# A change to a kernel

A Trainium2 kernel in raw Bass. Each change is traced through the code before it is run; then its result is given, and at the end why.

## The inputs

From the reference program:

~~~python
kernel_name = 'mk_conv_preact_d2_conv_nhwc128_1a0757'
~~~

The reference program's inputs, by name, type and shape:

~~~text
x: float32 [16, 128, 128, 128]
L0_conv_w_qkv: float32 [128, 384]
L0_conv_w_out: float32 [128, 128]
L0_conv_b_out: float32 [128]
L0_conv_g_ln: float32 [1, 1, 1, 128]
L0_conv_b_ln: float32 [1, 1, 1, 128]
L1_conv_A_kernel: float32 [128, 7, 7]
L1_conv_B_kernel: float32 [128, 7, 7]
L1_conv_gate_A_kernel: float32 [128, 7, 7]
L1_conv_gate_B_kernel: float32 [128, 7, 7]
L1_conv_W_out: float32 [128, 128]
L1_conv_b_out: float32 [128]
~~~

## The kernel

This version passes the check below. Parts that the changes do not touch are left out, as marked.

~~~python
from contextlib import ExitStack
import numpy as np
import concourse.bass as bass
from concourse import mybir
F32 = mybir.dt.float32
BF16 = mybir.dt.bfloat16
ALU = mybir.AluOpType
ACT = mybir.ActivationFunctionType
AX = mybir.AxisListType
P = 128
IMGS, HT, WD, C = 16, 128, 128, 128
N = HT * WD
HEADS, DH = 4, 32
GROUP = 4
GN_EPS, LN_EPS, H_EPS = 1e-5, 1e-5, 1e-6
KS = 7
TAPS = KS * KS
STEPS = 8
EXP_MAX = 30.0
A_FREE = 1.0 - 0.5 ** STEPS
TPC = 8
CT = TPC * P
NCH = N // CT
ROWS_CH = CT // WD
BR, BC_ = 16, 8
NP_, NQ = HT // BR, WD // BC_
PADL = 3
QUADS = [(0, 0, 0, 0), (0, 1, 0, 2), (1, 0, 10, 0), (1, 1, 10, 2)]
CB = 4
NBLK = C // CB
GCH = 16
NGRP = C // GCH
BPG = GCH // CB
WCOL = 4 * (BC_ + BC_ - 2)
NCOL = 4 * BC_
NROW = 6
NARROW_J = NROW * BC_
NARROW_K = 64 + NARROW_J
# ... lines 39 to 48 left out
def build(nc, x, w_qkv, w_out0, b_out0, g_ln, b_ln, kB, kGB, kA, kGA, w_out1, b_out1,
          ident_d, group_d, head_d, sel_d, out):
    x1_d = nc.dram_tensor("x1_rows", (IMGS, HT, WD, C), F32).ap()
    x1s_d = nc.dram_tensor("x1_by_block_row", (IMGS, BR, WD, NP_, C), F32).ap()
    x1e_d = nc.dram_tensor("x1_first_column", (IMGS, BR, BC_, NP_, C), F32).ap()
    wide_d = nc.dram_tensor("toeplitz_wide", (NBLK, P, BR * CB * WCOL), BF16).ap()
    narrow_d = nc.dram_tensor("toeplitz_narrow", (NBLK, NARROW_K, NROW * CB * NCOL), BF16).ap()
    corner_d = nc.dram_tensor("corner_factors", (IMGS, C, TAPS), F32).ap()
    norm_d = nc.dram_tensor("norm_rows", (IMGS, 2, C), F32).ap()
    with ExitStack() as whole:
# ... lines 59 to 76 stand in the diff
    def then(self, ins):
        ins.then_inc(self.sem, 1)
        self.n += 1
        self.eng.wait_ge(self.sem, self.n)
def setup(nc, kB, kGB, ident_d, group_d, sel_d, b_ln, wide_d, narrow_d, ident, group, bln_col):
    NB = BR * 2 + 6 * 2
    BANKS = 4
    STORED = 16 * BPG * (len(BANDS) + 2)
    with ExitStack() as ctx:
        sb = lambda n, s, d=F32: ctx.enter_context(nc.sbuf_tensor(n, s, d))
        ps = lambda n, s, d=F32: ctx.enter_context(nc.psum_tensor(n, s, d))
        sem = lambda n: ctx.enter_context(nc.semaphore(n))
# ... lines 89 to 94 left out
        psT = [ps(f"psT{k}", [P, 512]) for k in range(BANKS)]
        s_const = sem("a_const")
# ... lines 97 to 101 left out
        block = ctx.enter_context(nc.Block())
# ... lines 103 to 105 left out
        def evac(eng_copy, j, k, half):
            q, dp, dq, r, c0 = rows[j]
            ns = BC_ - c0
            src = psT[k][:, 0:ns * 4 * GCH].rearrange("p (s m c) -> p c m s", m=4, c=GCH)
            if q < 2:
                dst = wtab[half][:, r, :, q * 32:q * 32 + 4 * ns].rearrange("p c (m s) -> p c m s", m=4)
            else:
                dst = ntab[half][:, q - 2, r - (BR - NROW)].rearrange("p c (m s) -> p c m s", m=4)[:, :, :, c0:]
            return eng_copy(dst, src)
        @block.sync
        def _(sp):
            sp.wait_ge(s_dve, 1)
            for dst, src in ((ident[:], ident_d), (group[:], group_d), (self32[:], sel_d),
                             (taps[0:TAPS, 0, :], kB), (taps[0:TAPS, 1, :], kGB), (bln_col[:], b_ln)):
                sp.dma_start(dst, src).then_inc(s_const, 16)
            with sp.Fori(0, NGRP // 2) as it:
                for half in range(2):
                    for k in range(BANKS):
                        sp.wait_ge(s_tfree[k], it * (2 * NB // BANKS) + (half + 1) * (NB // BANKS))
                    for b in range(BPG):
                        blk = it * (2 * BPG) + half * BPG + b
                        cs = slice(b * CB, (b + 1) * CB)
                        for g, (lo, hi) in enumerate(BANDS):
                            ps_ = slice(g * 32, (g + 1) * 32)
                            sp.dma_start(wide_d[blk, ps_, lo * CB * WCOL:hi * CB * WCOL].rearrange(
                                "p (r e) -> p r e", r=hi - lo),
                                wtab[half][ps_, lo:hi, cs, :].rearrange("p r c e -> p r (c e)")
                            ).then_inc(s_tstored[half], 16)
                        for z, (lo, n) in enumerate(((0, 64), (64, NARROW_J))):
                            sp.dma_start(narrow_d[blk, lo:lo + n].rearrange("p (r e) -> p r e", r=NROW),
                                         ntab[half][0:n, z, :, cs, :].rearrange("p r c e -> p r (c e)")
                                         ).then_inc(s_tstored[half], 16)
            for half in range(2):
                sp.wait_ge(s_tstored[half], STORED * NGRP // 2)
        @block.tensor
        def _(pe):
            pe.wait_ge(s_ready, 1)
            with pe.Fori(0, NGRP) as g:
                for j, (q, dp, dq, r, c0) in enumerate(rows):
                    k = j % BANKS
                    pe.wait_ge(s_tfree[k], g * (NB // BANKS) + j // BANKS)
                    i0 = 21 - (r + 6 - BR * dp)
                    for s in range(c0, BC_):
                        j0 = 13 - (s + 6 - BC_ * dq)
                        mm = nc.tensor.matmul(
                            psT[k][:, (s - c0) * 4 * GCH:(s - c0 + 1) * 4 * GCH],
                            sel[:, j0, i0:i0 + BR, :].rearrange("t i j -> t (i j)"), tap_hl[:, :, bass.ds(g * GCH, GCH)],
                            start=True, stop=True)
                    mm.then_inc(s_trow, 1)
        @block.scalar
        def _(act):
            with act.Fori(0, NGRP // 2) as it:
                for half in range(2):
                    for j in range(1, NB, 2):
                        act.wait_ge(s_trow, it * (2 * NB) + half * NB + j + 1)
                        if j == 1:
                            act.wait_ge(s_tstored[half], it * STORED)
                        evac(nc.scalar.copy, j, j % BANKS, half).then_inc(s_tfree[j % BANKS], 1)
        @block.vector
        def _(dve):
            t = Tally(dve, s_dve)
            t.then(nc.vector.memset(taps[:], 0.0))
            dve.wait_ge(s_const, 16 * NCONST)
            for j0 in range(14):
                t.then(nc.vector.tensor_copy(sel[:, j0], self32[:].rearrange("t (a b) -> t a b", b=ZJ)[:, :, j0:j0 + BC_]))
            t.then(nc.vector.tensor_scalar(taps[:, 0, :], taps[:, 0, :], 0.5, None, ALU.mult))
            t.then(nc.vector.tensor_copy(tap_hl[:, 0:2, :], taps[:]))
            for half in range(2):
                t.then(nc.vector.memset(ntab[half][:].rearrange("p q r c e -> p (q r c e)"), 0.0))
            nc.vector.tensor_tensor(tap_hl[:, 2:4, :], taps[:], tap_hl[:, 0:2, :],
                                    ALU.subtract).then_inc(s_ready, 1)
            with dve.Fori(0, NGRP // 2) as it:
                for half in range(2):
                    for j in range(0, NB, 2):
                        dve.wait_ge(s_trow, it * (2 * NB) + half * NB + j + 1)
                        if j == 0:
                            dve.wait_ge(s_tstored[half], it * STORED)
                        evac(nc.vector.tensor_copy, j, j % BANKS, half).then_inc(s_tfree[j % BANKS], 1)
def norm_scale(nc, dve, t, psG, stat, var, s_stat):
    t.then(nc.vector.tensor_copy(stat[:].rearrange("p a b -> p (a b)"), psG[:, 0:2 * IMGS]))
    t.then(nc.vector.tensor_tensor(var[:], stat[:, 0, :], stat[:, 0, :], ALU.mult))
    ins = nc.vector.tensor_tensor(var[:], stat[:, 1, :], var[:], ALU.subtract)
    ins.then_inc(s_stat, 1)
    dve.wait_ge(s_stat, 1)
    nc.vector.tensor_scalar(var[:], var[:], 0.0, GN_EPS, ALU.max, ALU.add).then_inc(s_stat, 1)
    dve.wait_ge(s_stat, 2)
def layer0(nc, x, w_qkv, w_out0, b_out0, g_ln, head_d, x1_d, x1s_d, x1e_d, ident, group, sums2):
# ... lines 193 to 196 left out
    with ExitStack() as ctx:
        sb = lambda n, s, d=F32: ctx.enter_context(nc.sbuf_tensor(n, s, d))
        ps = lambda n, s, d=F32: ctx.enter_context(nc.psum_tensor(n, s, d))
        sem = lambda n: ctx.enter_context(nc.semaphore(n))
# ... lines 201 to 249 left out
        psO = ps("psProj", [P, CT])
        psC = ps("psCtx", [P, 512])
        psG = ps("psGram", [P, 512])
        s_const = sem("b_const")
# ... lines 254 to 264 left out
        s_st = sem("b_stat_steps")
# ... lines 266 to 302 left out
        block = ctx.enter_context(nc.Block())
# ... lines 304 to 543 left out
        def _(dve):
# ... lines 545 to 604 left out
            def add_up(n, gb):
# ... lines 606 to 611 left out
                nc.vector.scalar_tensor_tensor(acc[:], acc[:], corr[:, m:m + 1], psC[:, 0:C],
                                               ALU.mult, ALU.add).then_inc(acc_done, 1)
            def mean_context(img, gb):
# ... lines 615 to 617 left out
                nc.vector.tensor_scalar(accn[:], acc[:], rk[:], None, ALU.mult).then_inc(s_m, 1)
# ... lines 619 to 626 left out
            def sum_q(n, gb):
# ... lines 628 to 630 left out
                nc.vector.tensor_reduce(qsum[:, m, :], qv, AX.X, ALU.add).then_inc(s_qsum, 1)
                dve.wait_ge(s_qsum, gb)
                nc.vector.reciprocal(qinv[:, m, :], qsum[:, m, :]).then_inc(s_qinv, 1)
            def centre_q(n, gb):
# ... lines 635 to 641 left out
                nc.vector.tensor_tensor(qv, v, mx, ALU.subtract).then_inc(q_subbed, 1)
            def take_gram(img, gc):
                dve.wait_ge(g_done, gc - 2)
                nc.vector.tensor_copy(gsum[:, 0:1], psG[:, C:W1])
                nc.vector.tensor_tensor(gram[:], psG[:, 0:C], ident[:], ALU.mult).then_inc(s_gram, 1)
                dve.wait_ge(s_gram, img * 2 - 1)
                nc.vector.tensor_reduce(gsum[:, 1:2], gram[:], AX.X, ALU.add).then_inc(s_gram, 1)
                dve.wait_ge(s_gram, img * 2)
                at = slice(img - 1, img) if isinstance(img, int) else bass.ds(img - 1, 1)
                nc.vector.tensor_copy(sums2[:, :, at].squeeze(2), gsum[:]).then_inc(g_taken, 1)
            def image(img, steps):
                for n in range(steps):
# ... lines 654 to 660 left out
                    if n == 1 and image_live(img):
                        dve.wait_ge(s_m, img * 7 + 5)
                        nc.vector.tensor_tensor(ctxT[:], psC[:, 256:384], head[:], ALU.mult).then_inc(s_m, 1)
                    if live(img, gc - 2):
                        scale_rows(n, gc)
                    if n == 1 and image_live(img):
                        dve.wait_ge(s_m, img * 7 + 7)
                        dve.wait_ge(o_ready, img * NCH)
                        nc.vector.tensor_tensor(M[:], psC[:, 384:512], brow[:], ALU.add).then_inc(s_mready, 1)
# ... lines 670 to 688 left out
        def _(pool):
            nc.gpsimd.memset(half[:], -0.5).then_inc(s_fill, 1)
            nc.gpsimd.memset(ceps[:], C * LN_EPS).then_inc(s_fill, 1)
            pool.wait_ge(s_fill, 2)
            def image(img, steps):
                for n in range(steps):
                    ga, gb, gc = indices(img, n)
                    if live(img, gc - 2):
                        pool.wait_ge(s_vsum, gc - 1)
                        nc.gpsimd.tensor_tensor(rstd[:, n % 2, :], vsum[:, n % 2, :], ceps[:], ALU.add
                                                ).then_inc(s_rstd1, 1)
                        pool.wait_ge(s_rstd1, gc - 1)
                        nc.gpsimd.tensor_tensor(rstd[:, n % 2, :], rstd[:, n % 2, :], half[:], ALU.pow
                                                ).then_inc(s_rstd, 1)
                    if n == 0 and image_live(img + 1):
                        pool.wait_ge(s_st, (img + 1) * 5 + 4)
                        nc.gpsimd.tensor_tensor(norm[:, 0:1], var[:], half[:, 0:1], ALU.pow).then_inc(s_pow, 1)
                    if live(img, gc - 2):
                        m, owner = (n - 2) % NCH, img if n >= 2 else img - 1
                        pool.wait_ge(s_y, gc - 1)
                        nc.gpsimd.tensor_tensor(y[:], y[:], grow[:].unsqueeze(1).to_broadcast([P, TPC, C]), ALU.mult
                                                ).then_inc(s_yg, 1)
                        pool.wait_ge(s_yg, gc - 1)
                        pool.wait_ge(s_xc[m % 4], owner * (4 * NCH) + m // 4 * 16 + 16)
                        v = xc[m % 4][:, :, 0:C]
                        nc.gpsimd.tensor_tensor(v, v, y[:], ALU.add).then_inc(s_x1, 1)
                    if live(img, gb - 1):
                        pool.wait_ge(s_qinv, gb)
                        k = (n - 1) % 2
                        qv = q[k][:].rearrange("p t (h d) -> p (t h) d", d=DH)
# ... lines 719 to 743 stand in the diff
        bb = sb("bb", [P, 2])
        half = sb("minus_half2", [P, IMGS])
# ... lines 746 to 753 stand in the diff
        s_pow = sem("c_pow")
# ... lines 755 to 786 stand in the diff
            pool.wait_ge(s_pow, 1)
            pool.wait_ge(s_stat, 2)
            nc.gpsimd.tensor_tensor(scale2[:], var[:], half[:], ALU.pow).then_inc(s_pow, 1)
        @block.tensor
        def _(pe):
            pe.wait_ge(s_sums, 1)
            nc.tensor.matmul(psG[:, 0:2 * IMGS], group[:], stat[:].rearrange("p a b -> p (a b)"),
                             start=True, stop=True).then_inc(s_sums, 1)
# ... lines 795 to 829 stand in the diff
            bln = lambda: bln_col[:]
            t.then(nc.vector.tensor_scalar(cross[:], sums2[:, 0, :], bln(), 2.0, ALU.mult, ALU.mult))
            t.then(nc.vector.tensor_tensor(cross[:], sums2[:, 1, :], cross[:], ALU.add))
            t.then(nc.vector.tensor_scalar(bb[:, 0:1], bln(), float(N), None, ALU.mult))
            t.then(nc.vector.tensor_tensor(bb[:, 1:2], bb[:, 0:1], bln(), ALU.mult))
            t.then(nc.vector.tensor_scalar(stat[:, 0, :], sums2[:, 0, :], bb[:, 0:1], None, ALU.add))
            nc.vector.tensor_scalar(stat[:, 1, :], cross[:], bb[:, 1:2], None, ALU.add).then_inc(s_sums, 1)
            dve.wait_ge(s_sums, 2)
            norm_scale(nc, dve, t, psG, stat, var, s_stat)
            dve.wait_ge(s_pow, 2)
            t.then(nc.vector.tensor_scalar(stat[:, 0, :], stat[:, 0, :], bln(), -1.0, ALU.subtract, ALU.mult))
# ... lines 841 to 876 stand in the diff
    WR, NR, DR, CR = 3, 2, 2, 3
    STG, RES = 3, 4
# ... lines 879 to 884 stand in the diff
        sem = lambda n: ctx.enter_context(nc.semaphore(n))
        xhl = [sb(f"xhl{k}", [P, NBLK, 2, MB, CB], BF16) for k in range(2)]
        down = sb("down", [P, DR, 2, P, CB], BF16)
        wide = sb("wide", [P, WR, BR, CB, WCOL], BF16)
        narrow = sb("narrow", [P, NR, NROW, CB, NCOL], BF16)
        stage = [sb(f"stage{k}", [P, NP_, C]) for k in range(STG)]
        ubuf = sb("ubuf", [P, GCH, OP])
        hT = sb("hT", [C, 2, HS * P])
        res = sb("res", [P, RES, BC_ * C])
# ... lines 894 to 898 left out
        psC = [ps(f"psC{k}", [P, CB, 2, P]) for k in range(CR)]
        psH = ps("psH", [C, HS, P])
        psO = ps("psO", [P, HS * C])
        s_const = sem("d_const")
        s_chain = sem("d_chain")
        s_bias = sem("d_bias")
        s_bias_k = sem("d_bias_k")
# ... lines 906 to 911 stand in the diff
        s_wrap = sem("d_wrap")
        s_down = sem("d_down")
# ... lines 914 to 918 left out
        xh_done = sem("d_xh")
# ... lines 920 to 931 left out
        s_added = sem("d_added")
        block = ctx.enter_context(nc.Block())
# ... lines 934 to 939 stand in the diff
        downs = down[:].rearrange("p k a m e -> p (k a m e)").bitcast(F32).rearrange(
            "p (k a q b w) -> p k a q (b w)", k=DR, a=2, q=NQ, w=CW)
        def words(b):
            return xhl[b][:].rearrange("p k a m e -> p (k a m e)").bitcast(F32).rearrange(
                "p (k a q f) -> p k a q f", a=2, k=NBLK, q=NQ + 1)
        def planes(b):
            return xhl[b][:].rearrange("p k a m e -> p (k a m e)").bitcast(F32).rearrange(
                "p (c f) -> p c f", c=C)[:, :, 0:OP]
        def column(st):
            return st // 2 if st % 2 else NQ // 2 + st // 2
# ... lines 950 to 957 stand in the diff
        def wide_before(blk):
            return blk - WR if blk >= WR else (-2, -1, -3)[blk]
        def stage_before(st):
            return st - STG if st >= STG else (-1, -3, -2)[st]
        def uses(n, ring, k):
            return (n - k + ring - 1) // ring
        def known(count):
            return not isinstance(count, int) or count > 0
# ... lines 966 to 968 left out
        def fixes(t):
# ... lines 970 to 978 stand in the diff
                    sp.wait_ge(conv_ready, count)
                for g in (0, 2, 1, 3):
                    lo, hi = BANDS[g]
                    rows = slice(g * 32, (g + 1) * 32)
                    sp.dma_start(wide[rows, blk % WR, lo:hi].rearrange("p r c e -> p (r c e)"),
                                 wide_d[blk, rows, lo * CB * WCOL:hi * CB * WCOL]).then_inc(s_w[blk % WR], 16)
            def load_narrow(img, blk):
                count = img * NBLK + blk - NR + 1
                if known(count):
                    sp.wait_ge(conv_ready, count)
                sp.dma_start(narrow[0:NARROW_K, blk % NR].rearrange("p r c e -> p (r c e)"), narrow_d[blk]
                             ).then_inc(s_n[blk % NR], 16)
            def load_nrow(n):
                count = n * NST
                if known(count):
                    sp.wait_ge(s_normed, count)
# ... lines 995 to 1008 stand in the diff
                    sp.wait_ge(s_fixed, count)
                sp.dma_start(cor[:], corner_d[oi]).then_inc(s_cor, 16)
            def load_res(oi, r):
                k = r % RES
                count = 16 * (oi * (BR // RES) + r // RES)
                if known(count):
                    sp.wait_ge(s_out[k], count)
                src = x1_d[oi, r:HT:BR].rearrange("p (q s) c -> q p (s c)", s=BC_)
                sp.dma_start(res[:, k, :], src).then_inc(s_res[k], 16)
            def store(oi, r):
                sp.wait_ge(s_added, oi * HR + 2 * r + 2)
                dst = out[oi, r:HT:BR].rearrange("p (q s) c -> q p (s c)", s=BC_)
                sp.dma_start(dst, res[:, r % RES, :]).then_inc(s_out[r % RES], 16)
            def image(img, par, has_conv, has_out, has_stage):
# ... lines 1023 to 1026 left out
                for s in range(SLOTS):
                    blk = s // 2
                    if has_conv and s % 2:
# ... lines 1030 to 1033 left out
                        if blk + NR < NBLK:
                            load_narrow(img, blk + NR)
                        elif has_stage:
                            load_narrow(img + 1, blk + NR - NBLK)
                    if has_out and s >= 12 and s % 3 == 0 and s // 3 - 4 < BR:
                        store(img - 1, s // 3 - 4)
                    if has_out and s >= 4 and s % 3 == 1 and s // 3 - 1 < BR:
# ... lines 1041 to 1058 stand in the diff
            image(IMGS - 1, 1, True, True, False)
            image(IMGS, 0, False, True, False)
            for k in range(RES):
                sp.wait_ge(s_out[k], 16 * IMGS * BR // RES)
        @block.gpsimd
        def _(pool):
            def scale_stage(n, st):
# ... lines 1066 to 1073 stand in the diff
                pool.wait_ge(s_chain, 3)
                pool.wait_ge(s_scaled, scaled)
                count = img * NBLK + blk - DR + 1
                if known(count):
                    pool.wait_ge(conv_ready, count)
                if blk == 0:
                    pool.wait_ge(s_wrap, img + 1)
                    pool.wait_ge(xl_done, img * NST + NST)
                if not isinstance(img, int):
                    pool.sem_inc(s_go, 1)
                src, dst = words(par)[:, blk], downs[:, blk % DR]
# ... lines 1085 to 1089 left out
                nc.gpsimd.tensor_copy(dst[hi, :, :, last:], src[lo, :, 1:NQ + 1, 0:CW]).then_inc(s_down, 1)
# ... lines 1091 to 1104 left out
            for blk in range(DR):
                move_down(0, 0, blk, NST)
            image(0, 0, True, False, True)
            with pool.Fori(0, (IMGS - 2) // 2) as it:
                image(it * 2 + 1, 1, True, True, True)
                image(it * 2 + 2, 0, True, True, True)
# ... lines 1111 to 1116 stand in the diff
            TERMS = ((0, 0), (0, 1), (1, 0))
            def conv_wide(img, par, blk, ci):
                dst = psC[blk % CR][:, ci].rearrange("p v (r s) -> p r v s", s=BC_)
                tab = wide[:, blk % WR, :, ci, :]
# ... lines 1121 to 1129 left out
            def conv_narrow(blk, ci):
                dst = psC[blk % CR][:, ci].rearrange("p v (r s) -> p r v s", s=BC_)[:, BR - NROW:]
# ... lines 1132 to 1136 left out
            def conv_first(img, par, blk):
                if blk == 0:
                    pe.wait_ge(xh_done, img * NST + NST)
                    pe.wait_ge(xl_done, img * NST + NST)
                    pe.wait_ge(s_wrap, img + 1)
                count = img * NBLK + wide_before(blk) + 1
                if known(count):
                    pe.wait_ge(s_prod, count)
                k = blk % WR
                pe.wait_ge(s_w[k], img * (64 * uses(NBLK, WR, k)) + 64 * (blk // WR + 1))
                for ci in range(0, CB, 2):
                    conv_wide(img, par, blk, ci)
            def conv_second(img, par, blk):
                pe.wait_ge(s_n[blk % NR], img * (16 * NBLK // NR) + 16 * (blk // NR + 1))
# ... lines 1151 to 1157 left out
            def turn(oi, par, t):
                if t == 0:
                    pe.wait_ge(h_done, oi * NGRP + NGRP)
                count = oi * HR + t
                if known(count):
                    pe.wait_ge(ht_evac, count)
# ... lines 1164 to 1167 left out
            def project(oi, t):
# ... lines 1169 to 1171 left out
                count = oi * HR + t
                if known(count):
                    pe.wait_ge(s_added, count)
# ... lines 1175 to 1180 left out
            def image(img, par, has_conv, has_out, has_stage):
                for s in range(SLOTS):
# ... lines 1183 to 1186 left out
                    t = row_at(s)
                    if has_out and t >= 2:
# ... lines 1189 to 1194 stand in the diff
                image(it * 2 + 2, 0, True, True, True)
            image(IMGS - 1, 1, True, True, False)
            image(IMGS, 0, False, True, False)
        @block.scalar
        def _(act):
            def high_stage(n, par, st, old):
# ... lines 1201 to 1207 stand in the diff
                nc.scalar.activation(dst, psC[blk % CR][:, :, 1, :], ACT.Tanh, scale=0.5).then_inc(th_done, 1)
            def expo(img, g):
                act.wait_ge(s_expo, img * NGRP + g + 1)
                nc.scalar.activation(uflat, uflat, ACT.Exp).then_inc(s_exp, 1)
            def logarithm(img, g):
                act.wait_ge(s_exp, img * NGRP + g + 1)
                nc.scalar.activation(uflat, uflat, ACT.Ln, bias=1.0).then_inc(s_ln, 1)
            def evacuate(oi, t):
                act.wait_ge(ht_ready, oi * HR + t + 1)
                count = oi * HR + max(t - 1, 0)
                if known(count):
                    act.wait_ge(o_ready, count)
                nc.scalar.activation(hT[:, t % 2, :], psH[:].rearrange("p s m -> p (s m)"), ACT.Copy,
                                     bias=A_FREE * H_EPS, scale=A_FREE).then_inc(ht_evac, 1)
            def image(img, par, has_conv, has_out, has_stage):
                for s in range(SLOTS):
                    blk, g = s // 2, s // 2 // BPG
                    if s % 2:
# ... lines 1226 to 1229 left out
                        if blk == 0 and has_out:
                            expo(img - 1, NGRP - 1)
                    elif blk % BPG == 1:
                        if g and has_conv:
                            logarithm(img, g - 1)
                        if g == 0 and has_out:
# ... lines 1236 to 1245 stand in the diff
                image(it * 2 + 2, 0, True, True, True)
            image(IMGS - 1, 1, True, True, False)
            image(IMGS, 0, False, True, False)
        @block.vector
        def _(dve):
# ... lines 1251 to 1256 left out
            dve.wait_ge(s_const, 48)
            t_.then(nc.vector.tensor_tensor(bias, bias, bl, ALU.add))
            for i in range(3):
                ins = nc.vector.tensor_copy(bias3[:, i, :], bias)
                if i == 2:
                    t_.then(ins)
                else:
                    ins.then_inc(s_bias, 1)
                    dve.wait_ge(s_bias, i + 1)
# ... lines 1266 to 1277 stand in the diff
                v = words(par)
                nc.vector.tensor_copy(v[:, :, :, NQ, :], v[:, :, :, 0, :]).then_inc(s_wrap, 1)
            def product(img, par, blk):
                dve.wait_ge(th_done, img * NBLK + blk + 1)
                tb = planes(par)[:, blk * CB:(blk + 1) * CB]
                nc.vector.scalar_tensor_tensor(tb, tb, 1.0, psC[blk % CR][:, :, 0, :], ALU.add, ALU.mult).then_inc(s_prod, 1)
# ... lines 1284 to 1291 left out
            def fix(oi, t):
# ... lines 1293 to 1297 left out
                v = hT[:, t % 2, :].rearrange("p (s m) -> p s m", m=P)
                at = (NQ - 1) * NP_ + pr if side else pr
# ... lines 1300 to 1305 stand in the diff
                dve.wait_ge(s_res[k], 16 * (oi * (BR // RES)) + 16 * (r // RES + 1))
                part = res[:, k, (t % 2) * HS * C:(t % 2 + 1) * HS * C]
                nc.vector.tensor_tensor(part, psO[:], part, ALU.add).then_inc(s_added, 1)
            def image(img, par, has_conv, has_out, has_stage):
                for s in range(SLOTS):
# ... lines 1311 to 1323 left out
                    if has_out and 0 <= row_at(s - 1) < HR and row_at(s - 1) // 2 in FIX:
                        fix(img - 1, row_at(s - 1))
                    if has_stage and s >= 6 and s % 3 == 0 and s // 3 - 2 < NST:
                        shift_stage(img + 1, s // 3 - 2)
                    if has_stage and s >= 10 and s % 3 == 1 and s // 3 - 3 < NST:
# ... lines 1329 to 1334 stand in the diff
            for st in range(NST):
                shift_stage(0, st)
                low_stage(0, 0, st)
# ... lines 1338 to 1369 left out
~~~

## The check

Each version is built for the chip and then run in the instruction-level simulator with its race detector on. The run must end, and the outputs must be finite and agree with the reference within bounds. A version can fail by a data race, a semaphore race, a deadlock, NaN or inf, wrong values, a read of memory that it has not written, or a refusal by the build. The simulator fills memory that was never written with NaN and refuses most reads of bytes that still belong to an earlier tile.

## Change 1, to the kernel above

~~~diff
--- before.py
+++ after.py
@@ -59,18 +59,19 @@
         def keep(name, shape, dt=F32):
             return whole.enter_context(nc.sbuf_tensor(name, shape, dt))
         ident = keep("ident", [P, P])
+        scale2 = keep("scale2", [P, IMGS])
+        shift2 = keep("shift2", [P, IMGS])
         with ExitStack() as early:
             def hold(name, shape):
                 return early.enter_context(nc.sbuf_tensor(name, shape, F32))
             group = hold("group", [P, P])
             bln_col = hold("bln_col", [P, 1])
-            scale2 = hold("scale2", [P, IMGS])
-            shift2 = hold("shift2", [P, IMGS])
             sums2 = hold("sums2", [P, 2, IMGS])
             setup(nc, kB, kGB, ident_d, group_d, sel_d, b_ln, wide_d, narrow_d, ident, group, bln_col)
             layer0(nc, x, w_qkv, w_out0, b_out0, g_ln, head_d, x1_d, x1s_d, x1e_d, ident, group, sums2)
-            corner_block(nc, kA, kGA, x1_d, norm_d, corner_d, ident, group, bln_col, sums2, scale2, shift2)
-        layer1(nc, w_out1, b_out1, b_ln, x1_d, x1s_d, x1e_d, wide_d, narrow_d, norm_d, corner_d, ident, out)
+            norm_block(nc, norm_d, ident, group, bln_col, sums2, scale2, shift2)
+        layer1(nc, w_out1, b_out1, b_ln, kA, kGA, x1_d, x1s_d, x1e_d, wide_d, narrow_d, norm_d, corner_d, ident,
+               scale2, shift2, out)
 class Tally:
     def __init__(self, eng, sem):
         self.eng, self.sem, self.n = eng, sem, 0
@@ -719,25 +720,11 @@
                         iv = qinv[:, k, :].unsqueeze(2).to_broadcast([P, TPC * HEADS, DH])
                         nc.gpsimd.tensor_tensor(qv, qv, iv, ALU.mult).then_inc(s_qn, 1)
             all_images(pool, image)
-def corner_block(nc, kA, kGA, x1_d, norm_d, corner_d, ident, group, bln_col, sums2, scale2, shift2):
-    HW_ = KS - 1
-    WIN = 2 * HW_ + 1
-    LO, HI = HW_ * WIN, (HW_ + 1) * WIN
-    PIECES = [(0, WD - HW_, HW_), (HW_, 0, KS)]
+def norm_block(nc, norm_d, ident, group, bln_col, sums2, scale2, shift2):
     with ExitStack() as ctx:
         sb = lambda n, s, d=F32: ctx.enter_context(nc.sbuf_tensor(n, s, d))
         ps = lambda n, s, d=F32: ctx.enter_context(nc.psum_tensor(n, s, d))
         sem = lambda n: ctx.enter_context(nc.semaphore(n))
-        tok = sb("tok", [P, 2, 2, C])
-        win = sb("win", [C, WIN, WIN, IMGS])
-        gate = sb("gate", [C, KS, KS, IMGS])
-        a = sb("a", [C, KS, KS, IMGS])
-        cpow = sb("cpow", [C, KS, KS, IMGS])
-        cp1 = sb("cp1", [C, KS, KS, IMGS])
-        corner = sb("corner", [C, KS, KS, IMGS])
-        factors = sb("factors", [C, IMGS, TAPS])
-        ka = sb("ka", [C, TAPS])
-        kga = sb("kga", [C, TAPS])
         stat = sb("stat2", [P, 2, IMGS])
         var = sb("var2", [P, IMGS])
         cross = sb("cross", [P, IMGS])
@@ -746,8 +733,6 @@
         rows = sb("norm_rows_sb", [IMGS, 2, C])
         psG = ps("psG2", [P, 512])
         psR = ps("psR", [P, 2, 128])
-        psT = [ps(f"psTok{k}", [P, 2, P]) for k in range(2)]
-        s_const = sem("c_const")
         s_chain = sem("c_chain")
         s_sums = sem("c_sums")
         s_stat = sem("c_stat")
@@ -755,32 +740,12 @@
         s_norm = sem("c_norm_ready")
         s_rows = sem("c_rows")
         s_rout = sem("c_rows_out")
-        s_factors = sem("c_factors")
-        s_tok = [sem(f"c_tok{k}") for k in range(2)]
-        s_turned = sem("c_turned")
-        s_win = [sem(f"c_win{k}") for k in range(2)]
-        s_gate = sem("c_gate")
-        s_sig = sem("c_sigmoids")
         block = ctx.enter_context(nc.Block())
         @block.sync
         def _(sp):
-            sp.dma_start(ka[:], kA).then_inc(s_const, 16)
-            sp.dma_start(kga[:], kGA).then_inc(s_const, 16)
-            for pair in range(IMGS // 2):
-                for k in range(2):
-                    sp.wait_ge(s_win[k], pair * 4)
-                    im = x1_d[pair * 2 + k]
-                    for a, r, nr in ((0, HT - HW_, HW_), (1, 0, KS)):
-                        at = 0
-                        for _, c0, nj in PIECES:
-                            sp.dma_start(tok[at:at + nr * nj, k, a, :], im[r:r + nr, c0:c0 + nj, :]
-                                         ).then_inc(s_tok[k], 16)
-                            at += nr * nj
             sp.wait_ge(s_rows, 2)
             sp.dma_start(norm_d, rows[:]).then_inc(s_rout, 16)
-            sp.wait_ge(s_factors, 1)
-            sp.dma_start(corner_d.rearrange("i c e -> c i e"), factors[:]).then_inc(s_rout, 16)
-            sp.wait_ge(s_rout, 32)
+            sp.wait_ge(s_rout, 16)
         @block.gpsimd
         def _(pool):
             nc.gpsimd.memset(half[:], -0.5).then_inc(s_pow, 1)
@@ -795,35 +760,6 @@
             pe.wait_ge(s_norm, 1)
             nc.tensor.transpose(psR[0:IMGS, 0, :], scale2[:], ident[:])
             nc.tensor.transpose(psR[0:IMGS, 1, :], shift2[:], ident[:]).then_inc(s_rows, 1)
-            for pair in range(IMGS // 2):
-                for k in range(2):
-                    pe.wait_ge(s_tok[k], pair * 64 + 64)
-                    pe.wait_ge(s_win[k], pair * 4)
-                    nc.tensor.transpose(psT[k][:, 0, 0:LO], tok[0:LO, k, 0, :], ident[0:LO, 0:LO])
-                    nc.tensor.transpose(psT[k][:, 1, 0:HI], tok[0:HI, k, 1, :], ident[0:HI, 0:HI]
-                                        ).then_inc(s_turned, 1)
-        @block.scalar
-        def _(act):
-            act.wait_ge(s_norm, 1)
-            for pair in range(IMGS // 2):
-                for k in range(2):
-                    img = pair * 2 + k
-                    act.wait_ge(s_turned, pair * 2 + k + 1)
-                    for half_, rows_, nr in ((0, slice(0, HW_), HW_), (1, slice(HW_, WIN), KS)):
-                        at = 0
-                        for col, _, ncol in PIECES:
-                            cols = slice(col, col + ncol)
-                            src = psT[k][:, half_, at:at + nr * ncol].rearrange("p (r c) -> p r c", c=ncol)
-                            nc.scalar.activation(win[:, rows_, cols, img], src, ACT.Identity,
-                                                 bias=shift2[:, img:img + 1], scale=scale2[:, img:img + 1]
-                                                 ).then_inc(s_win[k], 1)
-                            at += nr * ncol
-            flat = lambda z: z[:].rearrange("p a b i -> p (a b i)")
-            act.wait_ge(s_gate, TAPS)
-            nc.scalar.activation(flat(gate), flat(gate), ACT.Sigmoid).then_inc(s_sig, 1)
-            act.wait_ge(s_gate, TAPS + 1)
-            nc.scalar.activation(flat(cpow), flat(a), ACT.Sigmoid, scale=-1.0).then_inc(s_sig, 1)
-            nc.scalar.activation(flat(corner), flat(a), ACT.Sigmoid).then_inc(s_sig, 1)
         @block.vector
         def _(dve):
             t = Tally(dve, s_chain)
@@ -841,36 +777,8 @@
             nc.vector.tensor_tensor(shift2[:], stat[:, 0, :], scale2[:], ALU.mult).then_inc(s_norm, 1)
             dve.wait_ge(s_rows, 1)
             nc.vector.tensor_copy(rows[:], psR[0:IMGS, :, :]).then_inc(s_rows, 1)
-            dve.wait_ge(s_const, 32)
-            for k in range(2):
-                dve.wait_ge(s_win[k], 4 * (IMGS // 2))
-            for u in range(KS):
-                for v in range(KS):
-                    i = u * KS + v
-                    src = win[:, HW_ - u:HW_ - u + KS, HW_ - v:HW_ - v + KS, :].rearrange("p a b i -> p a (b i)")
-                    dst = gate[:].rearrange("p a b i -> p a (b i)")
-                    if i == 0:
-                        ins = nc.vector.tensor_scalar(dst, src, kga[:, 0:1], None, ALU.mult)
-                    else:
-                        dve.wait_ge(s_gate, i)
-                        ins = nc.vector.scalar_tensor_tensor(dst, src, kga[:, i:i + 1], dst, ALU.mult, ALU.add)
-                    ins.then_inc(s_gate, 1)
-            f3 = lambda z: z[:].rearrange("p a b i -> p (a b) i")
-            dve.wait_ge(s_sig, 1)
-            nc.vector.tensor_tensor(f3(a), f3(gate), ka[:].unsqueeze(2).to_broadcast([C, TAPS, IMGS]),
-                                    ALU.mult).then_inc(s_gate, 1)
-            dve.wait_ge(s_sig, 3)
-            flat = lambda z: z[:].rearrange("p a b i -> p (a b i)")
-            for i in range(3):
-                t.then(nc.vector.tensor_scalar(flat(cp1), flat(cpow), 1.0, 1.0 if i else 1.0 / A_FREE,
-                                               ALU.add, ALU.mult))
-                if i == 2:
-                    nc.vector.tensor_tensor(factors[:].rearrange("p i e -> p e i"), f3(corner), f3(cp1), ALU.mult
-                                            ).then_inc(s_factors, 1)
-                else:
-                    t.then(nc.vector.tensor_tensor(flat(corner), flat(corner), flat(cp1), ALU.mult))
-                    t.then(nc.vector.tensor_tensor(flat(cpow), flat(cpow), flat(cpow), ALU.mult))
-def layer1(nc, w_out1, b_out1, b_ln, x1_d, x1s_d, x1e_d, wide_d, narrow_d, norm_d, corner_d, ident, out):
+def layer1(nc, w_out1, b_out1, b_ln, kA, kGA, x1_d, x1s_d, x1e_d, wide_d, narrow_d, norm_d, corner_d, ident,
+           scale2, shift2, out):
     MB = (NQ + 1) * NP_
     NST = NQ
     SLOTS = 2 * NBLK
@@ -879,6 +787,12 @@
     HR = 2 * BR
     HS = BC_ // 2
     OP = BR * BC_
+    TOK = 4
+    TAP0 = 6
+    HW_ = KS - 1
+    WIN = 2 * HW_ + 1
+    LO, HI = HW_ * WIN, (HW_ + 1) * WIN
+    PIECES = [(0, WD - HW_, HW_), (HW_, 0, KS)]
     with ExitStack() as ctx:
         sb = lambda n, s, d=F32: ctx.enter_context(nc.sbuf_tensor(n, s, d))
         ps = lambda n, s, d=F32: ctx.enter_context(nc.psum_tensor(n, s, d))
@@ -906,6 +820,16 @@
         s_w = [sem(f"d_wide{k}") for k in range(WR)]
         s_n = [sem(f"d_narrow{k}") for k in range(NR)]
         s_st = [sem(f"d_stage{k}") for k in range(STG)]
+        s_first = [sem(f"d_first_stage{st}") for st in range(NST)]
+        s_taps = sem("d_corner_taps")
+        s_tok = [sem(f"d_token{k}") for k in range(TOK)]
+        s_turned = [sem(f"d_token_turned{k}") for k in range(TOK)]
+        s_win = [sem(f"d_window{k}") for k in range(TOK)]
+        s_gate = sem("d_corner_gate")
+        s_sig = sem("d_corner_sigmoids")
+        s_poly = sem("d_corner_powers")
+        s_factors = sem("d_corner_ready")
+        s_cout = sem("d_corner_stored")
         s_turn = sem("d_stage_begun")
         s_nrow = sem("d_nrow")
         s_cor = sem("d_corner")
@@ -934,6 +858,25 @@
         uflat = ubuf[:].rearrange("p z f -> p (z f)")
         bias, bl = uflat[0:1, 0:C], uflat[0:1, C:2 * C]
         bias3 = uflat.bitcast(BF16)[0:1, 4 * C:7 * C].rearrange("p (a c) -> p a c", a=3)
+        early_stage = xhl[1][:].rearrange("p k a m e -> p (k a m e)").bitcast(F32)
+        def stage_of(n, st):
+            if isinstance(n, int) and n == 0:
+                return early_stage[:, st * NP_ * C:(st + 1) * NP_ * C].rearrange("p (b c) -> p b c", c=C)
+            return stage[st % STG][:]
+        resf = res[:].rearrange("p r f -> p (r f)")
+        NW, NF = WIN * WIN * IMGS, TAPS * IMGS
+        win = resf[:, 0:NW].rearrange("p (a b i) -> p a b i", a=WIN, b=WIN)
+        gatef = resf[:, NW:NW + NF]
+        gate_view = gatef.rearrange("p (a f) -> p a f", a=KS)
+        ka = resf[:, NW + NF:NW + NF + TAPS]
+        kga = resf[:, NW + NF + TAPS:NW + NF + 2 * TAPS]
+        cpow, corner, cp1 = (resf[:, z * NF:(z + 1) * NF] for z in range(3))
+        factors = gatef.rearrange("p (i e) -> p i e", e=TAPS)
+        tok = hT[:].rearrange("p a f -> p (a f)").rearrange("p (k a c) -> p k a c", k=TOK, a=2)
+        def psT(k):
+            return (psH[:], psO[:].rearrange("p (s c) -> p s c", c=C),
+                    psC[2][:, 0:2].rearrange("p c v m -> p (c v) m"),
+                    psC[2][:, 2:4].rearrange("p c v m -> p (c v) m"))[k]
         FIX = {HT - 3 + y - (NP_ - 1) * BR if y < 3 else y - 3: (NP_ - 1 if y < 3 else 0, y) for y in range(KS)}
         NFIX = 2 * len(FIX)
         CW = CB // 2
@@ -950,8 +893,8 @@
         def half_of(b, a, st):
             q = column(st)
             return xhl[b][:, :, a, q * NP_:(q + 1) * NP_, :].rearrange("p k b e -> p b k e")
-        def rows_of(st):
-            return stage[st % STG][:].rearrange("p b (k e) -> p b k e", e=CB)
+        def rows_of(n, st):
+            return stage_of(n, st).rearrange("p b (k e) -> p b k e", e=CB)
         ROW_AT = {6 + 3 * t // 2: t for t in range(HR + 2)}
         def row_at(s):
             return ROW_AT[s] if s in ROW_AT else -1
@@ -970,9 +913,6 @@
             return sum(1 for z in range(t + 1) if z // 2 in FIX)
         @block.sync
         def _(sp):
-            for dst, src in ((w[:], w_out1), (bias, b_out1.partition_broadcast(1)),
-                             (bl, b_ln.rearrange("c o -> o c"))):
-                sp.dma_start(dst, src).then_inc(s_const, 16)
             def load_wide(img, blk):
                 count = img * NBLK + wide_before(blk) + 1
                 if known(count):
@@ -995,14 +935,26 @@
                 sp.dma_start(nrow[:], norm_d[n].partition_broadcast(P)).then_inc(s_nrow, 16)
             def load_stage(n, st):
                 k, q = st % STG, column(st)
+                first = isinstance(n, int) and n == 0
                 count = n * NST + stage_before(st) + 1
-                if known(count):
+                if not first:
                     sp.wait_ge(xl_done, count)
                 if not isinstance(n, int) and column(st) == 0:
                     sp.sem_inc(s_turn, 1)
                 src = x1s_d[n, :, q * BC_ - PADL:(q + 1) * BC_ - PADL] if q else x1e_d[n]
-                sp.dma_start(stage[k][:].rearrange("p b c -> p (b c)"), src.rearrange("i j p c -> i j (p c)")
-                             ).then_inc(s_st[k], 16)
+                sp.dma_start(stage_of(n, st).rearrange("p b c -> p (b c)"), src.rearrange("i j p c -> i j (p c)")
+                             ).then_inc(s_first[st] if first else s_st[k], 16)
+            def load_tokens(i):
+                k = i % TOK
+                if i >= TOK:
+                    sp.wait_ge(s_win[k], i // TOK * 4)
+                im = x1_d[i]
+                for a, r, nr in ((0, HT - HW_, HW_), (1, 0, KS)):
+                    at = 0
+                    for _, c0, nj in PIECES:
+                        sp.dma_start(tok[at:at + nr * nj, k, a, :], im[r:r + nr, c0:c0 + nj, :]
+                                     ).then_inc(s_tok[k], 16)
+                        at += nr * nj
             def load_corner(oi):
                 count = oi * NFIX
                 if known(count):
@@ -1041,18 +993,31 @@
                         load_res(img - 1, s // 3 - 1)
                     if has_stage and s >= 2 and s % 3 == 2 and s // 3 < NST:
                         load_stage(img + 1, s // 3)
+            load_nrow(0)
+            for st in range(4):
+                load_stage(0, st)
+            for dst, src in ((w[:], w_out1), (bias, b_out1.partition_broadcast(1)),
+                             (bl, b_ln.rearrange("c o -> o c"))):
+                sp.dma_start(dst, src).then_inc(s_const, 16)
+            sp.dma_start(ka, kA).then_inc(s_taps, 16)
+            sp.dma_start(kga, kGA).then_inc(s_taps, 16)
+            for st in range(4, NST):
+                load_stage(0, st)
+                if st % 4 == 0:
+                    load_tokens(st // 4 - 1)
             sp.wait_ge(s_chain, 9)
             for i in range(3):
                 sp.dma_start(bias_k[i:i + 1, 0, :], bias3[:, i, :]).then_inc(s_bias_k, 16)
-            load_nrow(0)
-            for st in range(NST):
-                load_stage(0, st)
-                if st == STG:
-                    for blk in range(WR):
-                        load_wide(0, blk)
-                    for blk in range(NR):
-                        load_narrow(0, blk)
+            for blk in range(WR):
+                load_wide(0, blk)
+            for blk in range(NR):
+                load_narrow(0, blk)
+            for i in range(3, IMGS):
+                load_tokens(i)
             image(0, 0, True, False, True)
+            sp.wait_ge(s_factors, 1)
+            sp.dma_start(corner_d.rearrange("i c e -> c i e"), factors).then_inc(s_cout, 16)
+            sp.wait_ge(s_cout, 16)
             with sp.Fori(0, (IMGS - 2) // 2) as it:
                 image(it * 2 + 1, 1, True, True, True)
                 image(it * 2 + 2, 0, True, True, True)
@@ -1066,8 +1031,11 @@
                 if st == 0:
                     pool.wait_ge(s_nrow, n * 16 + 16)
                 k = st % STG
-                pool.wait_ge(s_st[k], n * (16 * uses(NST, STG, k)) + 16 * (st // STG + 1))
-                v = stage[k][:]
+                if isinstance(n, int) and n == 0:
+                    pool.wait_ge(s_first[st], 16)
+                else:
+                    pool.wait_ge(s_st[k], (n - 1) * (16 * uses(NST, STG, k)) + 16 * (st // STG + 1))
+                v = stage_of(n, st)
                 nc.gpsimd.tensor_tensor(v, v, nrow[:, 0:1, :].to_broadcast([P, NP_, C]),
                                         ALU.mult).then_inc(s_scaled, 1)
             def move_down(img, par, blk, scaled):
@@ -1111,6 +1079,13 @@
             image(IMGS - 1, 1, True, True, False)
         @block.tensor
         def _(pe):
+            for i in range(IMGS):
+                k = i % TOK
+                pe.wait_ge(s_tok[k], i // TOK * 64 + 64)
+                if i >= TOK:
+                    pe.wait_ge(s_win[k], i // TOK * 4)
+                nc.tensor.transpose(psT(k)[:, 0, 0:LO], tok[0:LO, k, 0, :], ident[0:LO, 0:LO])
+                nc.tensor.transpose(psT(k)[:, 1, 0:HI], tok[0:HI, k, 1, :], ident[0:HI, 0:HI]).then_inc(s_turned[k], 1)
             pe.wait_ge(s_const, 48)
             pe.wait_ge(s_chain, 9)
             pe.wait_ge(s_bias_k, 48)
@@ -1189,6 +1164,8 @@
                         project(img - 1, t - 2)
                     if has_out and 0 <= t < HR:
                         turn(img - 1, 1 - par, t)
+            for k in range(TOK):
+                pe.wait_ge(s_win[k], 4 * (IMGS // TOK))
             image(0, 0, True, False, True)
             with pe.Fori(0, (IMGS - 2) // 2) as it:
                 image(it * 2 + 1, 1, True, True, True)
@@ -1201,7 +1178,7 @@
                 act.wait_ge(s_normed, n * NST + st + 1)
                 if old:
                     act.wait_ge(ht_ready, (n - 2) * HR + 2 * st + 2)
-                nc.scalar.copy(half_of(par, 0, st), rows_of(st)).then_inc(xh_done, 1)
+                nc.scalar.copy(half_of(par, 0, st), rows_of(n, st)).then_inc(xh_done, 1)
             def gate(img, par, blk):
                 act.wait_ge(conv_ready, img * NBLK + blk + 1)
                 dst = planes(par)[:, blk * CB:(blk + 1) * CB]
@@ -1236,10 +1213,31 @@
                             logarithm(img - 1, NGRP - 1)
                     if has_out and 0 <= row_at(s) < HR:
                         evacuate(img - 1, row_at(s))
+                    if not has_out and has_stage and s == TAP0 + TAPS:
+                        act.wait_ge(s_gate, TAPS)
+                        nc.scalar.activation(gatef, gatef, ACT.Sigmoid).then_inc(s_sig, 1)
+                    if not has_out and has_stage and s == TAP0 + TAPS + 1:
+                        act.wait_ge(s_gate, TAPS + 1)
+                        nc.scalar.activation(cpow, gatef, ACT.Sigmoid, scale=-1.0).then_inc(s_sig, 1)
+                        nc.scalar.activation(corner, gatef, ACT.Sigmoid).then_inc(s_sig, 1)
                     if has_stage and s >= 8 and s % 3 == 2 and s // 3 - 2 < NST:
                         high_stage(img + 1, 1 - par, s // 3 - 2, has_out)
+            def window(i):
+                k = i % TOK
+                act.wait_ge(s_turned[k], i // TOK + 1)
+                for half_, rows_, nr in ((0, slice(0, HW_), HW_), (1, slice(HW_, WIN), KS)):
+                    at = 0
+                    for col, _, ncol in PIECES:
+                        src = psT(k)[:, half_, at:at + nr * ncol].rearrange("p (r c) -> p r c", c=ncol)
+                        nc.scalar.activation(win[:, rows_, col:col + ncol, i], src, ACT.Identity,
+                                             bias=shift2[:, i:i + 1], scale=scale2[:, i:i + 1]).then_inc(s_win[k], 1)
+                        at += nr * ncol
             for st in range(NST):
                 high_stage(0, 0, st, False)
+                if st >= 4:
+                    window(st - 4)
+            for i in range(NST - 4, IMGS):
+                window(i)
             image(0, 0, True, False, True)
             with act.Fori(0, (IMGS - 2) // 2) as it:
                 image(it * 2 + 1, 1, True, True, True)
@@ -1266,12 +1264,12 @@
                     t_.then(nc.vector.tensor_tensor(bias, bias, bias3[:, i, :], ALU.subtract))
             def shift_stage(n, st):
                 dve.wait_ge(s_scaled, n * NST + st + 1)
-                v = stage[st % STG][:]
+                v = stage_of(n, st)
                 nc.vector.tensor_tensor(v, v, nrow[:, 1:2, :].to_broadcast([P, NP_, C]),
                                         ALU.add).then_inc(s_normed, 1)
             def low_stage(n, par, st):
                 dve.wait_ge(xh_done, n * NST + st + 1)
-                nc.vector.tensor_tensor(half_of(par, 1, st), rows_of(st), half_of(par, 0, st), ALU.subtract
+                nc.vector.tensor_tensor(half_of(par, 1, st), rows_of(n, st), half_of(par, 0, st), ALU.subtract
                                         ).then_inc(xl_done, 1)
             def wrap_stage(n, par):
                 dve.wait_ge(xl_done, n * NST + NST)
@@ -1300,6 +1298,35 @@
                 v = v[:, 1:, at] if side else v[:, :, at]
                 k = cor[:, yy * KS:yy * KS + 3] if side else cor[:, yy * KS + 3:yy * KS + 7]
                 nc.vector.tensor_tensor(v, v, k, ALU.mult).then_inc(s_fixed, 1)
+            def tap(i):
+                u, v = i // KS, i % KS
+                src = win[:, HW_ - u:HW_ - u + KS, HW_ - v:HW_ - v + KS, :].rearrange("p a b i -> p a (b i)")
+                if i == 0:
+                    dve.wait_ge(s_taps, 32)
+                    for k in range(TOK):
+                        dve.wait_ge(s_win[k], 4 * (IMGS // TOK))
+                    ins = nc.vector.tensor_scalar(gate_view, src, kga[:, 0:1], None, ALU.mult)
+                else:
+                    dve.wait_ge(s_gate, i)
+                    ins = nc.vector.scalar_tensor_tensor(gate_view, src, kga[:, i:i + 1], gate_view, ALU.mult, ALU.add)
+                ins.then_inc(s_gate, 1)
+            def amplitude():
+                dve.wait_ge(s_sig, 1)
+                f = gatef.rearrange("p (e i) -> p e i", i=IMGS)
+                nc.vector.tensor_tensor(f, f, ka.unsqueeze(2).to_broadcast([C, TAPS, IMGS]), ALU.mult
+                                        ).then_inc(s_gate, 1)
+            def power(i):
+                dve.wait_ge(s_sig, 3)
+                dve.wait_ge(s_poly, 3 * i)
+                nc.vector.tensor_scalar(cp1, cpow, 1.0, 1.0 if i else 1.0 / A_FREE, ALU.add, ALU.mult).then_inc(s_poly, 1)
+                dve.wait_ge(s_poly, 3 * i + 1)
+                if i == 2:
+                    f = lambda z: z.rearrange("p (e i) -> p e i", i=IMGS)
+                    nc.vector.tensor_tensor(factors.rearrange("p i e -> p e i"), f(corner), f(cp1), ALU.mult
+                                            ).then_inc(s_factors, 1)
+                else:
+                    nc.vector.tensor_tensor(corner, corner, cp1, ALU.mult).then_inc(s_poly, 1)
+                    nc.vector.tensor_tensor(cpow, cpow, cpow, ALU.mult).then_inc(s_poly, 1)
             def add(oi, t):
                 r, k = t // 2, t // 2 % RES
                 dve.wait_ge(o_ready, oi * HR + t + 1)
@@ -1329,6 +1356,13 @@
                         low_stage(img + 1, 1 - par, s // 3 - 3)
                     if has_stage and s == 56:
                         wrap_stage(img + 1, 1 - par)
+                    if not has_out and has_stage:
+                        if TAP0 <= s < TAP0 + TAPS:
+                            tap(s - TAP0)
+                        if s == TAP0 + TAPS + 1:
+                            amplitude()
+                        if TAP0 + TAPS + 3 <= s < TAP0 + TAPS + 6:
+                            power(s - TAP0 - TAPS - 3)
                 if has_conv:
                     product(img, par, NBLK - 1)
                     exponent(img, par, NGRP - 1)
~~~

### Trace

1. The hunks in order.
- `build`: `scale2`, `shift2` move from `hold` to `keep`; `corner_block` becomes `norm_block`; `layer1` gains `kA`, `kGA`, `scale2`, `shift2`.
- `norm_block`: the corner tiles, `psT`, seven semaphore names, the token loads, transposes, the scalar block and the tap chain go; the final wait becomes `s_rout` 16.
- `layer1` constants: `TOK` 4, `TAP0` 6, `WIN` 13, `LO` 78, `HI` 91.
- New semaphores: `s_first` (16), `s_tok`, `s_turned`, `s_win` (4 each), and six single ones.
- New aliases: `early_stage` on `xhl[1]`; `win`, `gatef`, `ka`, `kga`, `cpow`, `corner`, `cp1`, `factors` on `res`; `tok` on `hT`; `psT(k)` on `psH`, `psO`, `psC[2]`.
- `rows_of` takes `n`.
- Sync: the prologue is reordered; `load_stage` has a first-image path; `load_tokens` is new; `corner_d` is stored after image 0.
- Pool: `scale_stage` waits `s_first`, or `s_st` on `n - 1`.
- PE: 16 transpose pairs at the start, and `s_win` waits before image 0.
- Scalar: `window`, and three sigmoids inside image 0.
- Vector: `tap`, `amplitude`, `power` inside image 0.

2. `norm_block`. One DMA remains on `s_rout` and the wait is 16. The waits removed from the vector block (`s_const`, `s_win`, `s_gate`, `s_sig`) guarded only removed work. `scale2` and `shift2` are written here and now outlive `early`, so `window` reads written bytes.

3. Alias sizes. `xhl[1]` holds 32·2·136·4 bf16 = 17408 words, since MB = 17·8 = 136. Sixteen stages need 16·1024 = 16384 words, which fits. `res` holds 4·1024 = 4096 words: `win` is 0..2703, `gatef` 2704..3487, `ka` 3488..3536, `kga` 3537..3585. `cpow`, `corner`, `cp1` cover 0..2351, inside `win`. `hT` holds 2·512 = 1024 words, and `tok` needs 4·2·128 = 1024. PSUM: `psC` is 3×2 banks, `psH` and `psO` one each; `psT(2)` and `psT(3)` are the two separate banks of `psC[2]`. Nothing runs past its tensor, and the four slots use four banks. The new semaphores number 34; the total cannot be formed from the printed lines.

4. Token ring. A load is four DMAs: 36 + 42 = 78 rows and 42 + 49 = 91 rows, so +64 on `s_tok[k]`. PE waits `i // TOK * 64 + 64`: 64 for i = 0, 128 for i = 5, 256 for i = 15. Can a second load into slot k fill that count early? Load i waits `s_win[k]` ≥ `i // TOK * 4`, which follows the transposes of i − 4 and therefore their `s_tok` wait. PE rewrites `psT(k)` only after the same `s_win` count. Both reuses are ordered.

5. Cycles in the prologue. Sync issues all 16 first stages without a wait, tokens 0..2 among them, then waits `s_chain` 9, which needs only the `s_const` loads already issued. `load_tokens(4)` waits `window(0)`, which follows `high_stage(0, 0, 4)`; that needs pool, vector and loads already issued. `window(3)` at st = 7 needs token 3, issued after `load_wide` and `load_narrow`, whose counts for blk 0..2 are −1, 0, −2 and so wait on nothing. Scalar runs windows 0..11 in the loop and 12..15 after it. No cycle forms.

6. Stage counts. `s_st[k]` no longer counts image 0. For n = 1, st = 0 pool waits 0 + 16; for n = 2, k = 0 it waits 16·6 + 16 = 112, with `uses(16, 3, 0)` = 6 loads in image 1. `load_stage(1, 0)` waits `xl_done` ≥ 16, st = 1 waits 14, st = 2 waits 15. These agree with the increments.

7. Reuse of `xhl[1]` as staging. `high_stage(1, 1, 0, False)` writes `xhl[1]` while `low_stage(0, 0, 15)` is the last reader of `early_stage`. The chain is `xl_done` 16, `load_stage(1, 0)`, `s_st[0]`, `s_scaled` 17, `s_normed` 17, and then the copy. The wait on `xl_done` 16 at st = 0 closes it. `gate` and `product` of image 0 write `xhl[0]` only.

8. PSUM handover. PE waits `s_win[k]` ≥ 16 for every k before `image(0, ...)`, so `psC[2]` is free of scalar reads before block 2 is written. `psH` and `psO` are next written in image 1. The convolution flags are in lines left out.

9. Corner chain, in slots. SLOTS is 64. Taps run at s = 6..54 and bring `s_gate` to 49. Scalar at s = 55 waits 49 and sets `s_sig` 1. `amplitude` at s = 56 waits 1 and sets `s_gate` 50. Scalar at s = 56 waits 50 and sets `s_sig` 3. Does scalar at s = 56 block something vector needs before `amplitude`? Printed vector work at s = 56 is `wrap_stage`, waiting on vector's own `xl_done`; `low_stage` for st = 15 ran at s = 55 after `high_stage` st = 15 at s = 53. At s = 57 `shift_stage` would need st = 17, beyond NST. The slots of `gate` and `product` are in lines left out. On the printed lines the chain advances.

10. Overwrite of `win` by `cpow` and `corner`. Scalar holds `s_gate` 50, after all taps read `win`. The two sigmoids write disjoint ranges and only read `gatef`. `cp1` is written by vector after `s_sig` 3, which carries the same knowledge.

11. `power`, at s = 58, 59, 60. For i = 0, `cp1` is written (`s_poly` 1), the wait for 1 passes, then `corner *= cp1` (2) and `cpow *= cpow` (3). Does the squaring race the earlier read of `cpow`? That read belongs to the instruction awaited at `s_poly` 1. For i = 1 the waits are 3 and 4, for i = 2 they are 6 and 7. `factors` overwrites `gatef` after `s_sig` 3, when scalar has finished reading it. The arithmetic equals the removed loop: the same scalars, and in-place `gatef` replaces `a` with layout (e, i).

12. Release of `res`, `hT`, `corner_d`. Sync waits `s_factors` 1, stores, and waits `s_cout` 16 before the loop. `load_res(0, r)` and `load_corner(0)` belong to image 1, so they follow it, and `res` and `corner_d` are ordered. `evacuate(0, 0)` writes `hT` after `ht_ready`, which PE raises after its `s_win` waits, and each `s_win` count follows `s_turned`; the token reads are complete by then.

13. Bias buffer. `bias` and `bl` now load after four stages, still counting 48 on `s_const`; `ka` and `kga` use `s_taps` 32, awaited in `tap(0)` before `amplitude` on the same engine. Vector waits `s_const` before its first `shift_stage`, and those DMAs need nothing from vector.

14. Legality. The transposes write fp32 into single banks, at most column 218. The tap operands are three-dimensional views with unit inner step, as in the removed code. `factors` as DMA source is [128, 16, 49] with partitions in dim 0. `known` is dropped only for n ≥ 1, where the counts are positive.

15. Weighing. No printed line leaves an access unordered, and no count disagrees. The riskiest new access is the write of image 1 into `xhl[1]` over the staged rows of image 0, closed by `sp.wait_ge(xl_done, count)` with count 16 in `load_stage(1, 0)`. Remaining risk lies in the unprinted slot code and the semaphore total. The forecast is a pass.

Verdict before the run: it passes the check (chance of passing: 66 in 100).

### Result

The version passed the check. It also gave the right result on a Trainium2 chip.

## Why change 1 passed

A near version failed with a data race:

~~~text
PsumBankConflict: PSUM bank conflict (core 0): Activation READ(psH) and the earlier PE WRITE(psH) both use PSUM bank 6, partitions 0-31, and nothing orders them: the earlier instruction is PE instruction #17911 and engine Activation is only synchronized with PE instructions through #17909.
Prior Instruction I-17816 :  PE Matmult out=[dt.float32@psH_set+384:[[512, 128], [1, 91]]] in=[dt.float32@ident_set:[[128, 91], [1, 91]], dt.float32@hT_set+384:[[1024, 91], [1, 128]]] start_tensor_calc=True stop_tensor_calc=True is_transpose=True tile_size=(128, 128) tile_position=(0, 0)  update:S[d_token_turned1]++1
[cut]
~~~

From that version to this one:

~~~diff
--- before.py
+++ after.py
@@ -875,6 +875,7 @@
         tok = hT[:].rearrange("p a f -> p (a f)").rearrange("p (k a c) -> p k a c", k=TOK, a=2)
         def psT(k):
-            v = (psH[:].rearrange("p s m -> p (s m)") if k < 2 else psO[:]).rearrange("p (k a m) -> p k a m", k=2, a=2)
-            return v[:, k % 2]
+            return (psH[:], psO[:].rearrange("p (s c) -> p s c", c=C),
+                    psC[2][:, 0:2].rearrange("p c v m -> p (c v) m"),
+                    psC[2][:, 2:4].rearrange("p c v m -> p (c v) m"))[k]
         FIX = {HT - 3 + y - (NP_ - 1) * BR if y < 3 else y - 3: (NP_ - 1 if y < 3 else 0, y) for y in range(KS)}
         NFIX = 2 * len(FIX)
@@ -1164,7 +1165,7 @@
                     if has_out and 0 <= t < HR:
                         turn(img - 1, 1 - par, t)
-            image(0, 0, True, False, True)
             for k in range(TOK):
                 pe.wait_ge(s_win[k], 4 * (IMGS // TOK))
+            image(0, 0, True, False, True)
             with pe.Fori(0, (IMGS - 2) // 2) as it:
                 image(it * 2 + 1, 1, True, True, True)
~~~

The most fragile place is the four-slot token ring in PSUM. PE writes slot k+1 while `window(i)` reads slot k, and `window` waits only on `s_turned[k]`.

The deciding rule is in the Trainium skill page "PSUM — Partial Sum Buffer": two engines on one bank and 32-partition quadrant collide even at disjoint columns. The message agrees.

In the near version `psT(0)` and `psT(1)` were the two halves of `psH`. I-17816 writes `psH_set+384` (256 + 128) over 91 columns and increments `d_token_turned1`, so it is the second transpose of slot 1. The Activation read is likely a `window` on slot 0, whose wait on `s_turned[0]` does not cover that write.

Here `psT(k)` returns `psH`, `psO`, `psC[2][:, 0:2]` and `psC[2][:, 2:4]`. Each is 512 fp32, one whole bank. Within a slot, `s_turned[k]` orders write before read, and `pe.wait_ge(s_win[k], i // TOK * 4)` orders the next write after those reads.

`psC[2]` is also the output of convolution block 2 in image 0. The wait `pe.wait_ge(s_win[k], 4 * (IMGS // TOK))`, 16 for each k, therefore stands before `image(0, 0, True, False, True)`. The new banks with the old wait position were not run.

The trace in hindsight. Step 3 decided it ("the four slots use four banks"), with steps 4 and 8 ordering reuse of those banks. Step 15 named `xhl[1]` as the riskiest access, while the near run failed on the `psT` banks.

At least three steps rested on left-out lines without saying so: step 5 on what raises `s_chain` to 9, step 8 on where `psH` and `psO` are next written, and step 12 on where `load_corner(0)` is called and where `ht_ready` is raised.

The pass settles two open doubts: the semaphore total in step 3 and the unprinted slots of `gate` and `product` in step 9.

To carry over. When a raw Bass change cuts existing PSUM tensors into ring slots with one semaphore per slot, work out the 2 KiB bank of every slot, since slots sharing a bank and quadrant collide at disjoint columns. Then check that the tensor's regular writer waits for the ring's last reader before its first write.
